# A change to a kernel

A Trainium2 kernel in raw Bass. Each change is traced through the code before it is run; then its result is given, and at the end why.

## The inputs

The reference program's inputs, by name, type and shape:

~~~text
x: float32 [4, 1024, 512]
ctx_768: float32 [4, 2048, 384]
mask_BxS_bf1: bool [4, 1024]
mask_BxS2_bf1: bool [4, 2048]
L0_attn_Wq: float32 [512, 512]
L0_attn_bq: float32 [512]
L0_attn_Wk: float32 [512, 512]
L0_attn_bk: float32 [512]
L0_attn_Wv: float32 [512, 512]
L0_attn_bv: float32 [512]
L0_attn_Wo: float32 [512, 512]
L0_attn_bo: float32 [512]
L0_xattn_Wq: float32 [512, 128]
L0_xattn_Wk: float32 [384, 128]
L0_xattn_Wv: float32 [384, 512]
L0_xattn_W_film_in: float32 [512, 1024]
L0_xattn_b_film_in: float32 [1024]
L0_xattn_W_film_out: float32 [512, 1024]
L0_xattn_b_film_out: float32 [1024]
L0_xattn_g_norm_in: float32 [512]
L0_xattn_b_norm_in: float32 [512]
L0_xattn_g_norm_out: float32 [512]
L0_xattn_b_norm_out: float32 [512]
L0_xattn_g_ffn: float32 [512]
L0_xattn_b_ffn: float32 [512]
L0_xattn_W1: float32 [512, 2048]
L0_xattn_b1: float32 [2048]
L0_xattn_W2: float32 [2048, 512]
L0_xattn_b2: float32 [512]
L0_xattn_log_dt: float32 [512]
L0_xattn_A_re: float32 [512, 64]
L0_xattn_A_im: float32 [512, 64]
L0_xattn_C_re: float32 [512, 64]
L0_xattn_C_im: float32 [512, 64]
L0_xattn_D_skip: float32 [512]
L0_xattn_mod_gate: float32 []
L0_ffn_W_exp: float32 [512, 2048]
L0_ffn_b_exp: float32 [2048]
L0_ffn_up_weights: float32 [11, 1024, 2, 2]
L0_ffn_up_bias: float32 [2048]
L0_ffn_down_weights: float32 [11, 1024, 2, 2]
L0_ffn_W_con: float32 [2048, 512]
L0_ffn_b_con: float32 [512]
L0_ffn_down_bias: float32 [512]
~~~

## The kernel

This version passes the check below. Parts that the changes do not touch are left out, as marked.

~~~python
import math
from contextlib import ExitStack
import numpy as np
import concourse.bass as bass
from concourse import mybir
F32 = mybir.dt.float32
F32R = mybir.dt.float32r
BF16 = mybir.dt.bfloat16
U8 = mybir.dt.uint8
ALU = mybir.AluOpType
ACT = mybir.ActivationFunctionType
AX = mybir.AxisListType
P = 128
B, S, D = 4, 1024, 512
# ... lines 15 to 22 left out
HC = HID // P
# ... lines 24 to 26 left out
SCALE = 1.0 / math.sqrt(32.0)
# ... lines 28 to 36 left out
    def sem(self, name):
        self.sems.append(self.ctx.enter_context(self.nc.semaphore(f"{self.name}_{name}")))
        return self.sems[-1]
# ... lines 40 to 51 left out
def stage_taps(nc, A, tap_rows, taps_out, folded):
# ... lines 53 to 59 left out
    with ExitStack() as ctx:
        st = Stage(nc, ctx, "tp")
        sb, psum, sem = st.sb, st.psum, st.sem
# ... lines 63 to 109 left out
        with nc.Block() as block:
# ... lines 111 to 223 left out
            def _(act):
                def rows_copied(c):
                    for n in range(NT):
# ... lines 227 to 229 left out
                        act.activation(kT[:, n % 2, :], ps_o[:, n % 2, 0:P], ACT.Copy).then_inc(s_oc, 1)
                for n in range(3 * DC):
                    act.wait_ge(s_fp, n + 1)
                    c = n % DC
                    act.activation(awT[:, n // DC, :, c * P:(c + 1) * P], ps_w[:, n % 2, :].rearrange("p (e q) -> p e q", e=DC),
                                   ACT.Copy).then_inc(s_fc, 1)
                for i in range(3):
                    for c in range(DC):
                        last = act.activation(wide[:, i, c, :], ones[:, :], ACT.Copy, scale=ab[:, i, c:c + 1])
                last.then_inc(s_wide, 1)
                for n in range(3 * DC, 5 * DC + 3):
# ... lines 241 to 244 left out
                    width = DC + 1 if n == 5 * DC else D
                    act.activation(fold[:, m % 2, 0:width], ps_w[:, n % 2, 0:width], ACT.Copy).then_inc(s_fc, 1)
                for c in range(DC):
                    for n in range(16):
# ... lines 249 to 252 left out
                        act.activation(tabT[i][:, 4 * g:4 * g + 4, :], ps_t[:, n % 2, :, :], ACT.Copy).then_inc(s_trc, 1)
                    if c >= 1:
                        act.wait_ge(s_kr, 16 * c)
                    for g in range(NG):
                        act.wait_ge(s_k, NG * c + g + 1)
                        act.activation(krow[:, g * G:(g + 1) * G, :], ps_k[:, g % 2, :, :], ACT.Copy).then_inc(s_kc, 1)
# ... lines 259 to 262 left out
            def _(dve):
# ... lines 264 to 274 left out
                def less_multiples(x, q, inv, parts):
# ... lines 276 to 279 left out
                    for part in parts:
                        dve.scalar_tensor_tensor(out=x, in0=q, scalar=-part, in1=x, op0=ALU.mult, op1=ALU.add)
# ... lines 282 to 293 left out
                def grow(table, c, which):
                    for k in range(STEPS):
# ... lines 296 to 299 left out
                        for part, (x, y, op) in enumerate(((pr, pi, ALU.subtract), (pi, pr, ALU.add))):
# ... lines 301 to 303 left out
                            dve.tensor_tensor(table[:, m:2 * m, part, :], tmp[:, 0, 0:m, :], tmp[:, 1, 0:m, :], op)
# ... lines 305 to 361 left out
                    dve.drain()
                    grow(tab[1], c, 1)
                    dve.drain().then_inc(s_tab[1], 1)
                first_table(0)
                dve.tensor_scalar(W[2], pw[:, 0, 0, 0, :, :], -1.0, None, ALU.add)
                dve.drain()
                li = pw[:, 0, 0, 1, :, :]
                tt(W[5], cre, W[2], ALU.mult)
                tt(W[6], cim, li, ALU.mult)
                tt(W[7], W[5], W[6], ALU.subtract)
                tt(W[5], cre, li, ALU.mult)
                tt(W[6], cim, W[2], ALU.mult)
                tt(W[8], W[5], W[6], ALU.add)
                tt(W[5], are, are, ALU.mult)
                tt(W[6], aim, aim, ALU.mult)
                tt(W[9], W[5], W[6], ALU.add)
                dve.reciprocal(W[9], W[9])
                dve.drain()
                mul(W[9], W[9], 2.0)
                tt(W[5], W[7], are, ALU.mult)
                tt(W[6], W[8], aim, ALU.mult)
                tt(W[5], W[5], W[6], ALU.add)
                tt(W[10], W[5], W[9], ALU.mult)
                tt(W[5], W[7], aim, ALU.mult)
                tt(W[6], W[8], are, ALU.mult)
                tt(W[5], W[5], W[6], ALU.subtract)
                tt(W[11], W[5], W[9], ALU.mult)
                second_table(0)
                for c in range(1, DC):
                    first_table(c)
                    second_table(c)
        st.clear()
def butterfly_layout(w):
    w = np.asarray(w)
    p = np.arange(P)
    parts = []
    for s in range(7):
        width = 2 ** s
        v = w[s].reshape(HC, P // (2 * width), width, 2, 2)
        v = v[:, p // (2 * width), :, :, p // width % 2]
        parts.append(v.transpose(0, 1, 3, 2).reshape(P, HC * 2 * width))
    return np.ascontiguousarray(np.concatenate(parts, axis=1))
def stage_butterfly(nc, A, w3_out, b3_out, w4_out):
    LOW = 7
    TOP = 4
    LEN = HC * 2 * (2 ** LOW - 1)
    GROUPS = HC // 4
    SLOTS = 4
    with ExitStack() as ctx:
        st = Stage(nc, ctx, "bf")
        sb, psum, sem = st.sb, st.psum, st.sem
        ident = sb("ident", [P, P])
        low_up = sb("low_up", [P, LEN])
        low_dn = sb("low_dn", [P, LEN])
        half = sb("half", [P, HC * P // 2])
        e_up = sb("e_up", [P, HC * P])
        e_dn = sb("e_dn", [P, HC * P])
        col_up = sb("col_up", [P, TOP, HC // 2, 4])
        col_dn = sb("col_dn", [P, TOP, HC // 2, 4])
        wx = sb("wx", [P, 2, HID])
        wT = sb("wT", [P, HC, D + 2])
        wc = sb("wc", [P, HC, D])
        part = sb("part", [P, SLOTS, 2, D + 2])
        upb = sb("upb", [P, HC])
        eT = sb("eT", [P, 2, P])
        out_t = sb("out_t", [P, 4, D])
        ps = psum("ps", [P, 2, 512])
        ps_b = psum("ps_b", [P, HC])
        ps_e = psum("ps_e", [P, 2, 512])
        s_id = sem("identity")
        s_lu = sem("low_up_loaded")
        s_ld = sem("low_down_loaded")
        s_cols = sem("columns_loaded")
        s_wx = [sem(f"w_exp_loaded{k}") for k in range(2)]
        s_wc = sem("w_con_loaded")
        s_eu = sem("up_blocks")
        s_ed = sem("down_blocks")
        s_tr = sem("transposed")
        s_trc = sem("transposed_copied")
        s_mm = sem("block_product")
# ... lines 442 to 447 stand in the diff
        s_rc = [sem(f"rows_copied{k}") for k in range(2)]
        s_eT = sem("down_matrix_transposed")
        s_eTc = sem("down_matrix_transposed_copied")
        s_d = sem("down_product")
        s_dc = sem("down_product_copied")
        s_out = [sem(f"stored{k}") for k in range(4)]
        s_b3 = sem("bias_stored")
        ORDERS = (tuple(reversed(range(TOP))), tuple(range(TOP)))
        def block_pairs(s):
            w = 2 ** s
            return [(q // w * 2 * w + q % w, q // w * 2 * w + q % w + w) for q in range(HC // 2)]
        def group_of(s, block):
            return [i // 2 for i, pair in enumerate(block_pairs(s)) if block in pair][0]
        with nc.Block() as block:
            @block.sync
            def _(sp):
                sp.dma_start(wc[:, :, :], A["L0_ffn_W_con"].rearrange("(c p) n -> p c n", p=P)).then_inc(s_wc, 16)
                for v, name in ((col_dn, "L0_ffn_down_weights"), (col_up, "L0_ffn_up_weights")):
                    for k in range(TOP):
                        sp.dma_start(v[:, k, :, :], A[name][LOW + k].rearrange("(q p) i j -> p q (i j)", p=P)).then_inc(s_cols, 16)
                sp.dma_start(low_dn[:, :], A["butterfly_down"]).then_inc(s_ld, 16)
                sp.dma_start(wT[:, :, D:D + 1], A["L0_ffn_b_exp"].rearrange("(c p o) -> p c o", p=P, o=1), allow_slow_non_contiguous=True).then_inc(s_cols, 16)
                sp.dma_start(upb[:, :], A["L0_ffn_up_bias"].rearrange("(c p) -> p c", p=P), allow_slow_non_contiguous=True)\
                  .then_inc(s_cols, 16)
                for n in range(HC):
                    sp.wait_ge(s_dc, n + 1)
                    sp.dma_start(w4_out[n * P:(n + 1) * P, :], out_t[:, n % 4, :]).then_inc(s_out[n % 4], 16)
                for n in range(4 * DC):
                    sp.wait_ge(s_rc[n % 2], n // 2 + 1)
                    c, g = n // 4, n % 4
                    sp.dma_start(w3_out[c * P:(c + 1) * P, g * 512:(g + 1) * 512], out_t[:, n % 4, :]).then_inc(s_out[n % 4], 16)
                for k in range(4):
                    sp.wait_ge(s_out[k], 16 * (4 * DC + HC) // 4)
            @block.gpsimd
            def _(pool):
                pool.memset(ident[:, :], 0.0)
                pool.drain()
# ... lines 485 to 490 stand in the diff
                for c in range(DC):
                    pe.wait_ge(s_wx[c % 2], 16 * (c // 2 + 1))
                    for g in range(4):
                        n = 4 * c + g
                        if n >= 2:
                            pe.wait_ge(s_trc, n - 1)
                        for q in range(4):
                            h = 4 * g + q
                            last = pe.transpose(ps[:, n % 2, q * P:(q + 1) * P], wx[:, c % 2, h * P:(h + 1) * P], ident[:, :])
                        last.then_inc(s_tr, 1)
                pe.wait_ge(s_trc, 16)
                pe.wait_ge(s_cols, 16 * 10)
                pe.wait_ge(s_eu, 1)
                for h in range(HC):
                    if h >= 2:
                        pe.wait_ge(s_mmc, h - 1)
                    blk = e_up[:, h * P:(h + 1) * P]
                    pe.matmul(ps_b[:, h:h + 1], blk, wT[:, h, D:D + 1], start=True, stop=True)
                    pe.matmul(ps[:, h % 2, :], blk, wT[:, h, 0:D], start=True, stop=True).then_inc(s_mm, 1)
                pe.wait_ge(s_mmc, HC)
                pe.wait_ge(s_ed, 1)
                pe.wait_ge(s_grp, TOP * GROUPS)
                def down_turned(h):
                    if h >= 2:
                        pe.wait_ge(s_eTc, h - 1)
                    pe.transpose(ps_e[:, h % 2, 0:P], e_dn[:, h * P:(h + 1) * P], ident[:, :]).then_inc(s_eT, 1)
                down_turned(0)
                for h in range(HC):
                    if h + 1 < HC:
                        down_turned(h + 1)
                    pe.wait_ge(s_eTc, h + 1)
                    if h >= 2:
                        pe.wait_ge(s_dc, h - 1)
                    pe.matmul(ps[:, h % 2, :], eT[:, h % 2, :], wc[:, h, :], start=True, stop=True).then_inc(s_d, 1)
                pe.wait_ge(s_dc, HC)
                pe.wait_ge(s_grp, 2 * TOP * GROUPS)
                for c in range(DC):
                    for g in range(4):
                        n = 4 * c + g
                        if n >= 2:
                            pe.wait_ge(s_rc[n % 2], n // 2)
                        for q in range(4):
                            h = 4 * g + q
                            last = pe.transpose(ps[:, n % 2, q * P:(q + 1) * P], wT[:, h, c * P:(c + 1) * P], ident[:, :])
                        last.then_inc(s_r, 1)
            @block.scalar
            def _(act):
                def w_exp(c):
                    if c >= 2:
                        act.wait_ge(s_tr, 4 * (c - 1))
                    act.dma_start(wx[:, c % 2, :], A["L0_ffn_W_exp"][c * P:(c + 1) * P, :]).then_inc(s_wx[c % 2], 16)
                def partners(matrix, i, q):
                    s = ORDERS[matrix][i]
                    x, col, width = (wc, col_dn, D) if matrix == 0 else (wT, col_up, D + 1)
                    a = block_pairs(s)[q][0]
                    n = (HC // 2) * (TOP * matrix + i) + q
                    if i >= 1:
                        act.wait_ge(s_grp, GROUPS * (TOP * matrix + i - 1) + group_of(ORDERS[matrix][i - 1], a) + 1)
                    elif matrix == 1:
# ... lines 550 to 559 stand in the diff
                        act.wait_ge(s_d, h - 1)
                    act.activation(eT[:, h % 2, :], ps_e[:, h % 2, 0:P], ACT.Copy).then_inc(s_eTc, 1)
                def product_copied(h):
                    act.wait_ge(s_d, h + 1)
                    if h >= 4:
                        act.wait_ge(s_out[h % 4], 16 * (h // 4))
                    act.activation(out_t[:, h % 4, :], ps[:, h % 2, :], ACT.Copy).then_inc(s_dc, 1)
                w_exp(0)
                w_exp(1)
                act.dma_start(low_up[:, :], A["butterfly_up"]).then_inc(s_lu, 16)
                act.wait_ge(s_wc, 16)
                act.wait_ge(s_cols, 16 * 10)
                for q in range(HC // 2):
                    partners(0, 0, q)
                for n in range(16):
                    act.wait_ge(s_tr, n + 1)
                    c, g = n // 4, n % 4
                    act.activation(wT[:, 4 * g:4 * g + 4, c * P:(c + 1) * P], ps[:, n % 2, :].rearrange("p (q t) -> p q t", q=4),
                                   ACT.Copy).then_inc(s_trc, 1)
                    if g == 3 and c + 2 < DC:
                        w_exp(c + 2)
                    if n % 2 == 1:
                        partners(0, 1, n // 2)
                for i in range(2, TOP):
                    for q in range(HC // 2):
                        partners(0, i, q)
                        h = (HC // 2) * (i - 2) + q
                        act.wait_ge(s_mm, h + 1)
                        act.activation(wT[:, h, 0:D], ps[:, h % 2, :], ACT.Copy).then_inc(s_mmc, 1)
                for i in range(TOP):
                    for q in range(HC // 2):
                        partners(1, i, q)
                        if i == 1:
                            if q == 0:
                                down_copied(0)
                                down_copied(1)
                        if i in (1, 2):
                            h = (HC // 2) * (i - 1) + q
                            product_copied(h)
                            if h + 2 < HC:
                                down_copied(h + 2)
                for n in range(0, 16, 2):
                    act.wait_ge(s_r, n + 1)
                    act.wait_ge(s_out[n % 4], 16 * (HC // 4 + n // 4))
                    act.activation(out_t[:, n % 4, :], ps[:, n % 2, :], ACT.Copy).then_inc(s_rc[0], 1)
                act.wait_ge(s_hi, 1)
                act.dma_start(b3_out.rearrange("(c p) -> p c", p=P), upb[:, :], allow_slow_non_contiguous=True).then_inc(s_b3, 16)
                act.wait_ge(s_b3, 16)
            @block.vector
            def _(dve):
                def low_blocks(low, e):
                    x, start = low[:, 0:2 * HC], 2 * HC
                    for s in range(1, LOW):
                        width = 2 ** s
                        out = e[:, 0:2 * HC * width] if s % 2 == 0 else half[:, 0:2 * HC * width]
                        w = low[:, start:start + 2 * HC * width].rearrange("p (c o j) -> p o c j", c=HC, o=2)
                        o4 = out.rearrange("p (c o j) -> p o c j", c=HC, o=2)
                        xr = x.rearrange("p (c j) -> p c j", c=HC)
                        for o in range(2):
                            dve.tensor_tensor(o4[:, o], xr, w[:, o], ALU.mult)
                        dve.drain()
                        x, start = out, start + 2 * HC * width
                def group(matrix, i, g):
                    s = ORDERS[matrix][i]
# ... lines 624 to 629 stand in the diff
                        dve.scalar_tensor_tensor(out=x[:, a, 0:width], in0=x[:, b, 0:width], scalar=col[:, s, q, other:other + 1],
                                                 in1=part[:, (n + q % 2) % SLOTS, 0, 0:width], op0=ALU.mult, op1=ALU.add)
                    dve.drain()
                    for q in (2 * g, 2 * g + 1):
                        a, b = block_pairs(s)[q]
                        dve.scalar_tensor_tensor(out=x[:, b, 0:width], in0=x[:, b, 0:width], scalar=col[:, s, q, 3:4],
                                                 in1=part[:, (n + q % 2) % SLOTS, 1, 0:width], op0=ALU.mult, op1=ALU.add)
                    dve.drain().then_inc(s_grp, 1)
                dve.wait_ge(s_wc, 16)
                dve.wait_ge(s_cols, 16 * 10)
                for g in range(GROUPS):
                    group(0, 0, g)
                dve.wait_ge(s_lu, 16)
                low_blocks(low_up, e_up)
                dve.drain().then_inc(s_eu, 1)
                for i in range(1, TOP):
                    for g in range(GROUPS):
                        group(0, i, g)
                dve.wait_ge(s_ld, 16)
                low_blocks(low_dn, e_dn)
                dve.drain().then_inc(s_ed, 1)
                dve.wait_ge(s_mmc, HC)
                dve.tensor_copy(wT[:, :, D:D + 1], ps_b[:, :].rearrange("p (h o) -> p h o", o=1))
                dve.drain().then_inc(s_bias, 1)
                for i in range(TOP):
                    for g in range(GROUPS):
                        group(1, i, g)
                dve.tensor_tensor(upb[:, :], upb[:, :], wT[:, :, D], ALU.add)
                dve.drain().then_inc(s_hi, 1)
                for n in range(1, 16, 2):
                    dve.wait_ge(s_r, n + 1)
                    dve.wait_ge(s_out[n % 4], 16 * (HC // 4 + n // 4))
                    dve.tensor_copy(out_t[:, n % 4, :], ps[:, n % 2, :]).then_inc(s_rc[1], 1)
        st.clear()
def stage_attention(nc, A, folded, x1_out, qt_out):
    SLOTS = 4
    with ExitStack() as ctx:
        st = Stage(nc, ctx, "at")
        sb, psum, sem = st.sb, st.psum, st.sem
        ident = sb("ident", [P, P])
        wxq = sb("wxq", [P, DC, P])
        bo = sb("bo", [P, D])
        m_qk = sb("m_qk", [P, DC, D])
        w_vo = sb("w_vo", [P, DC, D])
        u_k = sb("u_k", [P, DC + 1])
        u_q = sb("u_q", [P, D])
        dot = sb("dot", [P, D])
        dsum = sb("dsum", [P, 2, 1])
        b_row = sb("b_row", [P, D])
        w_own = sb("w_own", [P, TPB])
        w_oth = sb("w_oth", [P, TPB])
        neghalf = sb("neghalf", [P, 1])
        xk = sb("xk", [P, SLOTS, 2, D])
        xq = sb("xq", [P, SLOTS, D])
        xT = sb("xT", [P, 2, DC, 2 * P])
        tT = sb("tT", [P, DC, P])
        crow = sb("crow", [P, 2, 1])
        sc = sb("sc", [P, 2, 2 * P])
        mx = sb("mx", [P, 2, 2])
        p1 = sb("p1", [P, P])
        p2 = sb("p2", [P, P])
        den = sb("den", [P, 2, 2])
        rec = sb("rec", [P, 2])
        att = sb("att", [P, 2 * P])
        attT = sb("attT", [P, 2, P])
        oT = sb("oT", [P, DC, P])
        res = sb("res", [P, D])
        stats = sb("stats", [P, 6])
        mv = sb("mv", [P, 2])
        rstd = sb("rstd", [P, 1])
        x1 = sb("x1", [P, 2, D])
        x1T = sb("x1T", [P, DC, P])
        qhl = sb("qhl", [P, 2, 2, P], F32R)
        ps_x = psum("ps_x", [P, 2, 2 * 2 * P])
        ps_t = psum("ps_t", [P, DC, P])
        ps_s = psum("ps_s", [P, 4 * P])
        ps_c = psum("ps_c", [P, D])
        ps_x1 = psum("ps_x1", [P, DC, P])
        ps_o = psum("ps_o", [P, DC, P])
        ps_y = psum("ps_y", [P, D])
        s_w = sem("weights_loaded")
        s_const = sem("constants")
        s_x = [sem(f"x_loaded{k}") for k in range(SLOTS)]
        s_xT = sem("x_transposed")
        s_xTc = sem("x_transposed_copied")
        s_t = sem("t_done")
# ... lines 716 to 749 left out
        with nc.Block() as block:
# ... lines 751 to 865 left out
            def _(act):
                def x_copied(i, k):
# ... lines 868 to 870 left out
                    for h in range(2):
                        act.activation(xT[:, k, 2 * h:2 * h + 2, :], ps_x[:, h, :].rearrange("p (c q) -> p c q", c=2),
                                       ACT.Copy)
                    act.drain().then_inc(s_xTc, 1)
                def scores_copied(i, k):
                    act.wait_ge(s_s, i + 1)
                    act.wait_ge(s_crow, i + 1)
                    act.activation(sc[:, k, :], ps_s[:, 0:2 * P], ACT.Identity, bias=crow[:, k, :], scale=SCALE).then_inc(s_sc, 1)
# ... lines 879 to 885 left out
                def x1_copied(i):
                    act.wait_ge(s_x1T, i + 1)
                    act.wait_ge(s_q, i)
                    act.activation(x1T[:, :, :], ps_x1[:, :, :], ACT.Copy).then_inc(s_x1Tc, 1)
                def q_hi(i, k, stores):
                    act.wait_ge(s_q, i + 1)
                    act.wait_ge(s_sq[k], 32 * stores)
                    act.activation(qhl[:, k, 0, :], ps_c[:, P:2 * P], ACT.Copy).then_inc(s_qh, 1)
# ... lines 894 to 898 left out
                def tile(b, j, first, last):
# ... lines 900 to 902 left out
                    act.activation(attT[:, :, :], ps_s[:, 2 * P:4 * P].rearrange("p (h q) -> p h q", h=2), ACT.Copy).then_inc(s_aTc, 1)
# ... lines 904 to 907 left out
                    act.activation(oT[:, :, :], ps_o[:, :, :], ACT.Copy).then_inc(s_oc, 1)
# ... lines 909 to 1011 left out
def stage_keys(nc, A, kt_out, km_out):
    GROUPS = B * S2 // 512
    with ExitStack() as ctx:
        st = Stage(nc, ctx, "ky")
        sb, psum, sem = st.sb, st.psum, st.sem
# ... lines 1017 to 1038 left out
        with nc.Block() as block:
            @block.sync
            def _(sp):
# ... lines 1042 to 1049 left out
                with sp.Fori(1, GROUPS // 2) as j:
# ... lines 1051 to 1062 left out
            def _(pe):
# ... lines 1064 to 1083 left out
                with pe.Fori(1, GROUPS // 2) as j:
# ... lines 1085 to 1088 left out
                project(GROUPS - 1, 1)
            @block.scalar
            def _(act):
                def copies(g, k):
                    if not (isinstance(g, int) and g < 2):
                        act.wait_ge(s_k, g - 1)
                    for c in range(VC):
                        act.wait_ge(s_t, VC * g + c + 1)
                        act.activation(cT[:, k, c, :], ps_t[:, c, :], ACT.Copy).then_inc(s_tc, 1)
                def hi(g, k, stores):
                    act.wait_ge(s_k, g + 1)
                    act.wait_ge(s_st[k], 16 * stores)
                    act.activation(khl[:, k, 0, :], ps_k[:, k, :], ACT.Copy).then_inc(s_hi, 1)
# ... lines 1102 to 1108 left out
                with act.Fori(1, GROUPS // 2) as j:
# ... lines 1110 to 1115 left out
                store(GROUPS - 2, 0)
                hi(GROUPS - 1, 1, GROUPS // 2 - 1)
                store(GROUPS - 1, 1)
                for k in range(2):
                    act.wait_ge(s_st[k], 16 * GROUPS // 2)
            @block.vector
            def _(dve):
                dve.wait_ge(s_ms, 16)
                dve.tensor_scalar(mask[:, :], mask_u8[:, :], BIG, -BIG, ALU.mult, ALU.add).then_inc(s_mask, 1)
                with dve.Fori(0, GROUPS // 2) as j:
# ... lines 1126 to 1129 left out
def stage_cross(nc, A, qt_in, kt_in, km_in, ac_out):
# ... lines 1131 to 1136 left out
    HALF = S2 // 2
    with ExitStack() as ctx:
        st = Stage(nc, ctx, "xa")
        sb, psum, sem = st.sb, st.psum, st.sem
# ... lines 1141 to 1188 left out
        with nc.Block() as block:
# ... lines 1190 to 1334 left out
            def _(act):
                def copy(t, h):
# ... lines 1337 to 1340 left out
                    act.activation(s_buf[:, t % 2, h, :], ps_s[:, :, :].rearrange("p c n -> p (c n)"), ACT.Copy).then_inc(s_sc, 1)
                def denominators(t):
                    act.wait_ge(s_chk, t + 1)
                    for h in range(HEADS):
                        act.activation(e_top[:, h, :], top[:, t % 2, h, :], ACT.Exp, bias=nmax[:, t % 2, h:h + 1], scale=SCALE,
                                       accum_out=den[:, h:h + 1]).then_inc(s_den, 1)
                def exponentials(t, h):
                    if t >= 1 or h >= 2:
                        act.wait_ge(s_sel, HEADS * t + h - 1)
                    act.activation(prob[:, h % 2, :], s_buf[:, t % 2, h, :], ACT.Exp, bias=nmax[:, t % 2, h:h + 1],
                                   scale=SCALE).then_inc(s_exp, 1)
                def hi(t, g):
# ... lines 1353 to 1355 left out
                    act.activation(aT[:, 0, 4 * g:4 * g + 4, :], ps_t[:, g % 2, :, :], ACT.Copy).then_inc(s_aTh, 1)
                    if 4 * t + g >= 2:
                        act.wait_ge(s_aTl, 4 * t + g - 1)
                    act.activation(a32[:, g % 2, :, :], ps_t[:, g % 2, :, :], ACT.Copy).then_inc(s_a32, 1)
                def mixed(t):
# ... lines 1361 to 1363 left out
                    act.activation(ac[:, t % 2, :], ps_ac[:, :], ACT.Copy, scale=1.0 / HEADS).then_inc(s_acc_c, 1)
                def context_hi(b, g):
# ... lines 1366 to 1368 left out
                    act.activation(ctx_hl[:, 0, 2 * g:2 * g + 2, :], raw[:, g % 2, :, :], ACT.Copy).then_inc(s_chi, 1)
# ... lines 1370 to 1502 left out
def stage_film(nc, A, x1_in, ac_in, xin_out, so_out, sh_out):
    NF = 4
    SLOTS = 4
    with ExitStack() as ctx:
        st = Stage(nc, ctx, "fi")
        sb, psum, sem = st.sb, st.psum, st.sem
# ... lines 1509 to 1560 left out
        with nc.Block() as block:
# ... lines 1562 to 1645 left out
            def _(act):
                for c in range(VC):
                    act.wait_ge(s_wT, c + 1)
                    act.activation(wvT[:, :, c * P:(c + 1) * P], ps_w[:, c % 2, :].rearrange("p (e q) -> p e q", e=DC),
                                   ACT.Copy).then_inc(s_wTc, 1)
                n = 0
                for f in range(NF):
                    for c in range(VC):
                        act.wait_ge(s_fold, n + 1)
                        act.activation(wf[:, 0, c, f, :], ps_w[:, n % 2, :], ACT.Identity, scale=gate[:, 0:1]).then_inc(s_foh, 1)
# ... lines 1656 to 1665 left out
                def hi(t, k):
# ... lines 1667 to 1669 left out
                    act.activation(aT[:, k, 0, :, :].rearrange("p c q -> p (c q)"), ps_t[:, k, 0:DV], ACT.Copy).then_inc(s_th, 1)
# ... lines 1671 to 1759 left out
def stage_dft(nc, A, xin, taps, y_out):
# ... lines 1761 to 1763 left out
    with ExitStack() as ctx:
        st = Stage(nc, ctx, "df")
        sb, psum, sem = st.sb, st.psum, st.sem
# ... lines 1767 to 1793 left out
        with nc.Block() as block:
# ... lines 1795 to 1860 left out
            def _(act):
                for n in range(4):
                    act.wait_ge(s_m[n % 2], 16 * (n // 2 + 1))
                    act.activation(mats[:, 0, n // 2, n % 2, :, :], raw[:, n % 2, :, :], ACT.Copy).then_inc(s_mh, 1)
                def hi(n):
                    act.wait_ge(s_uv, n + 1)
                    act.wait_ge(s_f, MC * n)
                    for i in range(2):
                        act.activation(uv[:, i, 0, :, :], uvf[:, i, :, :], ACT.Copy).then_inc(s_hi, 1)
# ... lines 1870 to 1935 left out
def stage_idft(nc, A, y_in, conv_out):
    TC = S // 2 // P
    MC = S // P
    with ExitStack() as ctx:
        st = Stage(nc, ctx, "id")
        sb, psum, sem = st.sb, st.psum, st.sem
# ... lines 1942 to 1970 left out
        with nc.Block() as block:
# ... lines 1972 to 2025 left out
            def _(act):
                for n in range(4):
                    act.wait_ge(s_m[n % 2], 16 * (n // 2 + 1))
                    act.activation(mats[:, 0, n // 2, n % 2, :, :], mraw[:, n % 2, :, :], ACT.Copy).then_inc(s_mh, 1)
                def turned(n, k, stores):
                    act.wait_ge(s_rev, n + 1)
                    act.wait_ge(s_st[k], 32 * stores)
                    act.activation(rev[:, k, :], ps_rev[:, k, :], ACT.Copy).then_inc(s_rc, 1)
                def hi(b):
                    for q in range(MC):
# ... lines 2036 to 2038 left out
                        act.activation(y[:, q, 0, :, :], raw[:, q % 2, :, :], ACT.Copy).then_inc(s_hi, 1)
                def batch(b, first, last):
                    for t in range(TC):
# ... lines 2042 to 2047 left out
                        act.activation(a_sb[:, k, :], ps[:, k, 0, :], ACT.Copy).then_inc(s_a, 1)
# ... lines 2049 to 2079 left out
def stage_mlps(nc, A, w3, b3, w4, x1, conv, so_in, sh_in, x2, out):
    X = "L0_xattn_"
    N = 4 * P
    HALF = B * S // N
    GROUPS = 2 * HALF
    Q = N // P
    SLABS = HC // Q
    with ExitStack() as ctx:
        st = Stage(nc, ctx, "m")
        sb, psum, sem = st.sb, st.psum, st.sem
# ... lines 2090 to 2152 left out
        def in_groups(eng, group):
# ... lines 2154 to 2162 left out
            group(GROUPS - 1, 1, 1, 1, None)
# ... lines 2164 to 2171 left out
        def first_up(m):
            c, s = m % DC, m // DC
            part = slice(s * D, (s + 1) * D)
            return w1[:, 0, c, part], w1[:, 1, c, part], raw1[:, c, part]
        def second_up(n):
            part = slice(n * P, (n + 1) * P)
            return w1[:, 0, :, part], w1[:, 1, :, part], raw1[:, :, part]
        def bias_bank(s):
            return ps_o[:, 0, :] if s == 0 else ps_t[:, s % 2, :]
        with nc.Block() as block:
# ... lines 2182 to 2235 left out
            def _(pool):
# ... lines 2237 to 2299 left out
                for q in range(Q):
                    power("e", Q * (GROUPS - 1) + q)
            @block.tensor
            def _(pe):
# ... lines 2304 to 2361 left out
                def group(g, slot, prev, cur, next):
                    for n in range(HC):
# ... lines 2364 to 2369 left out
                        elif next is not None:
# ... lines 2371 to 2376 left out
            def _(act):
# ... lines 2378 to 2393 left out
                def hi(g, slot, q):
# ... lines 2395 to 2397 left out
                    act.activation(hT[:, slot, 0, :, q * P:(q + 1) * P], ps_t[:, q % 2, :].rearrange("p (c t) -> p c t", c=DC),
                                   ACT.Copy).then_inc(s_hi, 1)
# ... lines 2400 to 2407 left out
                def up_hi(m):
                    w_hi, w_lo, raw = first_up(m)
                    act.wait_ge(s_w1[m // DC], 16)
                    act.activation(w_hi, raw, ACT.Identity, scale=gf[:, m % DC:m % DC + 1]).then_inc(s_u_hi, 1)
                def down_hi(n):
                    act.wait_ge(s_w2[n // Q], 16)
                    act.activation(w2[:, 0, n, :], raw2[:, n, :], ACT.Copy).then_inc(s_d_hi, 1)
                def exchange_up(n):
                    w_hi, w_lo, raw = second_up(n)
                    act.wait_ge(s_w1[n % SLABS], 16 * (n // SLABS + 2))
                    act.activation(w_hi, raw, ACT.Copy).then_inc(s_u_hi, 1)
                def exchange_down(n):
                    act.wait_ge(s_w2[n % SLABS], 16 * (n // SLABS + 2))
                    act.activation(w2[:, 0, n, :], raw2[:, n, :], ACT.Copy).then_inc(s_d_hi, 1)
# ... lines 2422 to 2464 left out
                for q in range(Q):
                    store(GROUPS - 1, q, 1)
                for k in range(2):
                    act.wait_ge(s_st[k], 16 * Q * GROUPS // 2)
            @block.vector
            def _(dve):
# ... lines 2471 to 2520 left out
                def up_bias(s):
                    dve.wait_ge(s_bm, s + 1)
                    ps = bias_bank(s)
                    part = slice(s * Q, (s + 1) * Q)
                    dve.tensor_tensor(b1[:, 0, part], b1[:, 0, part], ps[:, part], ALU.add).then_inc(s_b1, 1)
# ... lines 2526 to 2593 left out
                add(GROUPS - 1, 1)
                for q in range(Q):
                    variance("e", xt[:, 1, q, :])
                    norm_e(GROUPS - 1, 1, q)
# ... lines 2598 to 2640 left out
~~~

## The check

Each version is built for the chip and then run in the instruction-level simulator with its race detector on. The run must end, and the outputs must be finite and agree with the reference within bounds. A version can fail by a data race, a semaphore race, a deadlock, NaN or inf, wrong values, a read of memory that it has not written, or a refusal by the build. The simulator fills memory that was never written with NaN and refuses most reads of bytes that still belong to an earlier tile. The race detector takes semaphore waits and drains, with what follows from them, as order. Queue order serves between TensorE's matmuls and transposes, except in the row-tile case below; on another engine it does not order a compute instruction's write after an earlier compute instruction's read, whatever the distance. It also counts as data races, when nothing orders them, two engines on one PSUM bank and 32-partition quadrant, reads included; two matmuls from different row tiles of one tiling mode into one bank and quadrant; and two Pool instructions in which different Q7 cores both read or both write the same 16 partitions, the cores being counted from each operand's start partition. A wait on an engine's compute instruction covers its earlier compute instructions. Most reads of SBUF or PSUM bytes last written under another tensor's name are refused, padding included.

## Change 1, to the kernel above

~~~diff
--- before.py
+++ after.py
@@ -442,6 +442,7 @@
         s_mmc = sem("block_product_copied")
         s_bias = sem("bias_copied")
         s_part = sem("partners_scaled")
+        s_part2 = sem("second_partners_scaled")
         s_grp = sem("groups_done")
         s_hi = sem("bias_done")
         s_r = sem("rows_transposed")
@@ -485,6 +486,27 @@
                 pool.affine_select(out=ident[:, :], in_=ident[:, :], compare_op=ALU.not_equal, fill=1.0,
                                    base=0, pattern=[[-1, P]], channel_multiplier=1)
                 pool.drain().then_inc(s_id, 1)
+                def partners(matrix, i, q):
+                    s = ORDERS[matrix][i]
+                    x, col, width = (wc, col_dn, D) if matrix == 0 else (wT, col_up, D + 1)
+                    a = block_pairs(s)[q][0]
+                    n = (HC // 2) * (TOP * matrix + i) + q
+                    if i >= 1:
+                        pool.wait_ge(s_grp, GROUPS * (TOP * matrix + i - 1) + group_of(ORDERS[matrix][i - 1], a) + 1)
+                    elif matrix == 1:
+                        pool.wait_ge(s_bias, 1)
+                        pool.wait_ge(s_mmc, HC)
+                    if n >= SLOTS:
+                        pool.wait_ge(s_grp, (n - SLOTS) // 2 + 1)
+                    other = 1 if matrix == 0 else 2
+                    pool.tensor_scalar(part[:, n % SLOTS, 1, 0:width], x[:, a, 0:width], col[:, s, q, other:other + 1], None, ALU.mult)\
+                        .then_inc(s_part2, 1)
+                pool.wait_ge(s_wc, 16)
+                pool.wait_ge(s_cols, 16 * 10)
+                for matrix in range(2):
+                    for i in range(TOP):
+                        for q in range(HC // 2):
+                            partners(matrix, i, q)
             @block.tensor
             def _(pe):
                 pe.wait_ge(s_id, 1)
@@ -550,10 +572,7 @@
                         act.wait_ge(s_bias, 1)
                     if n >= SLOTS:
                         act.wait_ge(s_grp, (n - SLOTS) // 2 + 1)
-                    other = 1 if matrix == 0 else 2
-                    act.activation(part[:, n % SLOTS, 0, 0:width], x[:, a, 0:width], ACT.Copy, scale=col[:, s, q, 0:1])
-                    act.activation(part[:, n % SLOTS, 1, 0:width], x[:, a, 0:width], ACT.Copy,
-                                   scale=col[:, s, q, other:other + 1]).then_inc(s_part, 1)
+                    act.activation(part[:, n % SLOTS, 0, 0:width], x[:, a, 0:width], ACT.Copy, scale=col[:, s, q, 0:1]).then_inc(s_part, 1)
                 def down_copied(h):
                     act.wait_ge(s_eT, h + 1)
                     if h >= 2:
@@ -624,6 +643,7 @@
                     x, col, width = (wc, col_dn, D) if matrix == 0 else (wT, col_up, D + 1)
                     n = (HC // 2) * (TOP * matrix + i) + 2 * g
                     dve.wait_ge(s_part, n + 2)
+                    dve.wait_ge(s_part2, n + 2)
                     other = 2 if matrix == 0 else 1
                     for q in (2 * g, 2 * g + 1):
                         a, b = block_pairs(s)[q]
~~~

### Trace

1. Inventory, in diff order.
 - Hunk 1 adds the semaphore `s_part2` through `sem(...)`.
 - Hunk 2 adds to the Pool queue a `partners(matrix, i, q)` and 64 calls of it. It reads `x[:, a, 0:width]` (`wc` or `wT`) and one column of `col_dn`/`col_up`, writes `part[:, n % SLOTS, 1, 0:width]`, increments `s_part2`, and waits on `s_wc`, `s_cols`, `s_grp`, `s_bias` and `s_mmc`.
 - Hunk 3 removes the second activation from the ACT `partners`, and moves `s_part`'s increment to the first one, which writes `part[:, n % SLOTS, 0, ...]`.
 - Hunk 4 adds `dve.wait_ge(s_part2, n + 2)` to `group`.

2. Constants. `low_blocks` and `ps_b` use `HC`; `h = 4 * g + q` with four g gives HC = 16. So HC // 2 = 8 pairs per level, GROUPS = 4, TOP = 4, and n runs 0..63. Groups number 32, two n each: group index k covers n = 2k and 2k+1. This agrees with `pe.wait_ge(s_grp, TOP * GROUPS)` = 16 for matrix 0 and 32 for both.

3. Semaphore budget and lifetime. This stage names about thirty semaphores, one more now; the Trainium skill gives 256 per NeuronCore. The new one is appended to `st.sems` like the rest. The body of `clear` is left out. The final increment (64) is waited for by DVE's last group, which asks for n + 2 = 62 + 2 = 64, so no increment of `s_part2` is outstanding when DVE finishes.

4. Operand legality on Pool. `pool.tensor_scalar(out, in, col[..., other:other + 1], None, ALU.mult)` has the argument form used by `dve.tensor_scalar(W[2], ..., -1.0, None, ALU.add)`, with a [P, 1] pointer scalar. `part`, `wc`, `wT`, `col_dn` and `col_up` come from `sb(...)`, hence SBUF; the rule that Pool cannot reach PSUM is not touched. The tensors carry no explicit dtype, and their shapes agree: 512 to 512 for matrix 0, 513 to 513 for matrix 1, within D + 2 = 514. The scalar index `s` is at most 3 in a TOP = 4 dimension, q at most 7 of 8. `block_pairs`, `group_of` and `ORDERS` are defined before the block.

5. First trips, n = 0..3. Pool waits `s_wc` 16, the single load of `wc`, and `s_cols` 160. Increments of `s_cols`: 2 × 4 column loads, one into `wT[:, :, D:D + 1]`, one into `upb`, ten in all, so 160 is the full count. No `s_grp` wait applies because n < 4 and i = 0. Pool writes slots 0..3, half 1. Could DVE's group 0 write `wc[:, a]` while Pool still reads it? `dve.wait_ge(s_part2, n + 2)` with n = 0 waits for 2, meaning Pool n = 0 and n = 1 are complete. Its writes touch only the a and b blocks of those two pairs. Pool n = 2, 3 read other a blocks, since the pairs of one level are disjoint. No overlap exists.

6. Slot reuse. At n = 4 Pool waits `s_grp >= 1`: group 0 has read slots 0 and 1, both halves, and its increment sits on `dve.drain()` after the second pair of reads. n = 5 waits 1, n = 6 and 7 wait 2. In the middle, n = 36: (32)//2 + 1 = 17, group 16 covers n = 32, 33. At the end, n = 63: 59//2 + 1 = 30, group 29 covers n = 58, 59, with 59 % 4 = 3 = 63 % 4. The same wait orders Pool's new write after its own older write of the slot, because that group had waited on `s_part2`.

7. Reading blocks from the previous level, i >= 1. Example: matrix 0, i = 1, where s = 2; q = 0 gives a = 0. Level 3 pairs (0, 8), q = 0, group 0; the wait is 4 * 0 + 0 + 1 = 1, raised after both scalar_tensor_tensor pairs of group 0. For a = 8 (q = 4), `group_of(3, 8)` finds the pair (0, 8) and the same group. Each a lies in exactly one pair, so index [0] exists. After that, only the current level's group writes a, and that group waits for Pool's own n. Both read-after-write and write-after-read are closed.

8. Matrix 1, i = 0 (n = 32). Pool waits `s_bias` 1 and `s_mmc` 16. ACT's last write of `wT[:, h, 0:D]` carries the 16th `s_mmc`; ACT's sixteen copies are i = 2 and 3 with q = 0..7. Column D is rewritten by `dve.tensor_copy(wT[:, :, D:D + 1], ...)`, and the following drain raises `s_bias`. So all 513 columns are settled before the read. The DMA into that column is behind `s_cols`.

9. Removed ACT access. The waits of ACT's `partners` stay; only one read of x and one write are gone. Does anything rest on `s_part` for half 1? The only printed reader of `part[..., 1, ...]` is `group`, now behind both semaphores. `s_part` still counts one per n. ACT and Pool write different halves, 0 and 1, with disjoint bytes, and both merely read x and col.

10. Deadlock. Pool's waits at index n depend on groups with index below n // 2, which need only earlier n from Pool. Pool's 32 matrix-0 trips need ACT only through DVE groups. ACT's order is unaltered; its `s_mm` waits need PE's `s_eu`, which DVE raises after group(0, 0, 3), reachable with n = 0..7. `s_bias` comes after all matrix-0 groups, while Pool has by then issued n = 31. `ident` is finished earlier on the queue, so `s_id` is raised before Pool first blocks. No cycle appears.

11. Pool neighbours and cores. The Trainium skill warns that consecutive Pool instructions are not a barrier between Q7 cores. Here every operand begins at partition 0 and spans 128, so each core handles its own 16 partitions in reads and writes alike; consecutive trips write different slots. Pool never reads `part`. `ident` is separate memory.

12. Values and port contention. `other` keeps 1 for matrix 0 and 2 for matrix 1, and the product x * col is what the activation with `scale` gave. DVE's two-input instructions may contend with Pool on the shared port; the skill describes that as blocking for the instruction, a timing matter only.

13. Weighing. The riskiest new access is Pool's read of `wT`/`wc` block a beside DVE's in-place updates; `pool.wait_ge(s_grp, ... group_of(...) + 1)` closes it on one side and `dve.wait_ge(s_part2, n + 2)` on the other. The left-out `Stage.clear` and the builder's acceptance of the Pool instruction remain small doubts. The forecast is a pass.

Verdict before the run: it passes the check (chance of passing: 91 in 100).

### Result

The version passed the check. It also gave the right result on a Trainium2 chip.

## Why change 1 passed

A near version failed with a data race:

~~~text
RaceCondition: Single-core race (core 0)
WRITE(bf_wc) without proper synchronization with prior op READ(bf_wc) which is Pool instruction #15, but this WRITE is only synchronized with Pool instructions through #12.
Prior Instruction I-2403 :  PL TensorScalarPtr wait:S[bf_columns_loaded]>=160 out=[dt.float32@bf_part_set+514:[[4112, 128], [1, 512]]] in=[dt.float32@bf_wc_set:[[8192, 128], [1, 512]], dt.float32@bf_col_dn_set+97:[[128, 128], [1, 1]]] op0=AluOpType.mult reverse0=False op1=AluOpType.bypass reverse1=False apply_transpose=False is_tensor_scalar_addr=False is_scalar_tensor_tensor=False is_tensor_tensor_scan=False negate_second_output=False  update:S[bf_second_partners_scaled]++1
[cut]
~~~

From that version to this one:

~~~diff
--- before.py
+++ after.py
@@ -644,4 +644,5 @@
                     n = (HC // 2) * (TOP * matrix + i) + 2 * g
                     dve.wait_ge(s_part, n + 2)
+                    dve.wait_ge(s_part2, n + 2)
                     other = 2 if matrix == 0 else 1
                     for q in (2 * g, 2 * g + 1):
@@ -650,5 +651,4 @@
                                                  in1=part[:, (n + q % 2) % SLOTS, 0, 0:width], op0=ALU.mult, op1=ALU.add)
                     dve.drain()
-                    dve.wait_ge(s_part2, n + 2)
                     for q in (2 * g, 2 * g + 1):
                         a, b = block_pairs(s)[q]
~~~

The riskiest spot is DVE's in-place update of block `a`. Pool now reads `x[:, a, 0:width]` for the second product, while `group` overwrites the same block in its first `scalar_tensor_tensor` pair. The added `dve.wait_ge(s_part2, n + 2)` stands ahead of that pair, so Pool's reads for n and n + 1 have completed.

The near version waited only after the first `dve.drain()`. That covered the read of `part[..., 1, ...]` but not the write of block `a`. Its message names WRITE(bf_wc) against Pool's read I-2403. Offset 514 in `part` is slot 0, half 1; `col_dn` offset 97 is 3 * 32 + 0 * 4 + 1, hence s = 3, q = 0, other = 1, with `wc` block 0. That is n = 0. The message does not name the writing instruction; likely it is group 0's first write, to a = 0.

Before the change both reads were on ACT, and `s_part` rode on the second, so one wait covered both. The rule comes from the Trainium skill: engines run in parallel and only semaphores order them. Slot reuse and earlier-level writes are held by Pool's `s_grp` waits.

The trace in hindsight. The forecast was right. Step 5 decided it: it asked whether group 0 could write `wc[:, a]` while Pool still reads it, and closed that with `dve.wait_ge(s_part2, n + 2)`, the line the near version had too late. Step 13 named the same access as the riskiest. The recounts hold: `s_cols` 160 from ten loads, waits of 1, 1, 2, 2 for n = 4..7, 17 at n = 36, 30 at n = 63, and a last DVE wait of 64. Steps 3 and 13 left `Stage.clear`, whose body is left out, and the builder's acceptance of Pool's `tensor_scalar` open; the pass settles both for this version, and the chip gave the right result. Step 4 named no dtype, since the default of `sb` is on left-out lines; the near version's message prints float32 for `part`, `wc` and `col_dn`.

To carry over. When part of a computation moves to another engine and its input is updated in place, check that the consumer's new wait precedes the first overwrite of that input, not just the first read of the moved result.
